# A change to a kernel

A Trainium2 kernel in raw Bass. Each change is traced through the code before it is run; then its result is given, and at the end why.

## The inputs

From the reference program:

~~~python
kernel_name = 'mk_decoder_preln_d2_seqx_r8_0bd736'
~~~

The reference program's inputs, by name, type and shape:

~~~text
x: float32 [16, 256, 128]
ctx_512: float32 [16, 64, 64]
L0_attn_in_proj_w: float32 [512, 128]
L0_attn_conv_w: float32 [256, 1, 4]
L0_attn_conv_b: float32 [256]
L0_attn_x_proj_w: float32 [40, 256]
L0_attn_dt_proj_w: float32 [256, 8]
L0_attn_dt_proj_b: float32 [256]
L0_attn_A_log: float32 [256, 16]
L0_attn_D: float32 [256]
L0_attn_out_proj_w: float32 [128, 256]
L0_attn_gate_w: float32 [8, 128]
L0_attn_w1: float32 [8, 512, 128]
L0_attn_w2: float32 [8, 128, 512]
L0_xattn_Wk: float32 [128, 128]
L0_xattn_bk: float32 [128]
L0_xattn_Wq: float32 [128, 128]
L0_xattn_bq: float32 [128]
L0_xattn_Wv: float32 [128, 128]
L0_xattn_bv: float32 [128]
L0_xattn_Wck: float32 [64, 128]
L0_xattn_bck: float32 [128]
L0_xattn_Wcq: float32 [128, 128]
L0_xattn_bcq: float32 [128]
L0_xattn_Wcv: float32 [64, 128]
L0_xattn_bcv: float32 [128]
L0_xattn_Wp: float32 [128, 128]
L0_xattn_bp: float32 [128]
L0_ffn_clip_x: float32 [1]
L0_ffn_clip_down: float32 [1]
L0_ffn_w_gate: float32 [352, 128]
L0_ffn_w_up: float32 [352, 128]
L0_ffn_w_down: float32 [128, 352]
L1_attn_w_in: float32 [128, 128]
L1_attn_w_out: float32 [128, 128]
L1_attn_w_gate: float32 [128, 128]
L1_attn_b_gate: float32 [128]
L1_attn_log_decay: float32 [64]
L1_attn_frequency: float32 [64]
L1_attn_coupling: float32 [4, 16, 16]
L1_attn_w_mlp1: float32 [512, 128]
L1_attn_b_mlp1: float32 [512]
L1_attn_w_mlp2: float32 [128, 512]
L1_attn_b_mlp2: float32 [128]
L1_attn_ln1_g: float32 [128]
L1_attn_ln1_b: float32 [128]
L1_attn_ln2_g: float32 [128]
L1_attn_ln2_b: float32 [128]
L1_xattn_ln1_g: float32 [128]
L1_xattn_ln1_b: float32 [128]
L1_xattn_ln2_g: float32 [128]
L1_xattn_ln2_b: float32 [128]
L1_xattn_a1_wq: float32 [16, 128, 32]
L1_xattn_a1_wk: float32 [16, 128, 32]
L1_xattn_a1_wv: float32 [16, 128, 32]
L1_xattn_a1_li1_w: float32 [512, 128]
L1_xattn_a1_li1_b: float32 [128]
L1_xattn_a1_lnx_g: float32 [128]
L1_xattn_a1_lnx_b: float32 [128]
L1_xattn_a1_lny_g: float32 [128]
L1_xattn_a1_lny_b: float32 [128]
L1_xattn_a1_ln3_g: float32 [128]
L1_xattn_a1_ln3_b: float32 [128]
L1_xattn_a1_li2_w: float32 [128, 512]
L1_xattn_a1_li2_b: float32 [512]
L1_xattn_a1_li3_w: float32 [512, 128]
L1_xattn_a1_li3_b: float32 [128]
L1_xattn_a2_wq: float32 [16, 128, 32]
L1_xattn_a2_wk: float32 [16, 64, 32]
L1_xattn_a2_wv: float32 [16, 64, 32]
L1_xattn_a2_li1_w: float32 [512, 128]
L1_xattn_a2_li1_b: float32 [128]
L1_xattn_a2_lnx_g: float32 [128]
L1_xattn_a2_lnx_b: float32 [128]
L1_xattn_a2_lny_g: float32 [64]
L1_xattn_a2_lny_b: float32 [64]
L1_xattn_a2_ln3_g: float32 [128]
L1_xattn_a2_ln3_b: float32 [128]
L1_xattn_a2_li2_w: float32 [128, 512]
L1_xattn_a2_li2_b: float32 [512]
L1_xattn_a2_li3_w: float32 [512, 128]
L1_xattn_a2_li3_b: float32 [128]
L1_ffn_Wr: float32 [8, 128]
L1_ffn_W1: float32 [8, 512, 128]
L1_ffn_W2: float32 [8, 128, 256]
~~~

## The kernel

This version passes the check below. Parts that the changes do not touch are left out, as marked.

~~~python
import itertools
import math
from contextlib import ExitStack
import concourse.bass as bass
from concourse import mybir
F32 = mybir.dt.float32
BF16 = mybir.dt.bfloat16
I32 = mybir.dt.int32
U32 = mybir.dt.uint32
ACT = mybir.ActivationFunctionType
ALU = mybir.AluOpType
AX_X = mybir.AxisListType.X
P = 128
NB, L = 16, 256
NT = NB * L // P
TB = L // P
C = 128
# ... lines 18 to 21 left out
def wait(eng, sem, value):
    if isinstance(value, int) and value <= 0:
        return
    eng.wait_ge(sem, value)
# ... lines 26 to 33 left out
class Steps:
# ... lines 35 to 38 left out
    def begin(self, turn):
        if isinstance(turn, int):
            if self.origin is None:
# ... lines 42 to 46 left out
        else:
            if self.origin is None:
# ... lines 49 to 73 left out
    def sb(self, name, shape, dt=F32):
        return self.ctx.enter_context(self.nc.sbuf_tensor(self.prefix + name, shape, dt))
# ... lines 76 to 153 left out
    def __init__(self, sc, ring=NT):
# ... lines 155 to 165 left out
def mamba(nc, xres, rt, ident, dram, mtag, store):
    NS, NP = 16, 8
    CH = 2 * NP
# ... lines 169 to 175 left out
    xs, _, filled = store
    first12, second, map_row, map_own, idx = rt.first, rt.second, rt.map_row, rt.map_own, rt.idx
    with ExitStack() as ctx:
        sc = Scope(nc, ctx, "s1_")
# ... lines 180 to 191 left out
        norm = Norm(sc, "n_", TB)
        stat = sc.sb("stat", [P, NT, 8])
        var = sc.sb("var", [P, NT, 1])
        nmean = sc.sb("nmean", [P, NT])
# ... lines 196 to 202 stand in the diff
        xnT = sc.sb("xnT", [P, TAPS - 1 + L])
        u = [sc.sb(f"u{s}", [P, 2, L]) for s in range(2)]
        sres = [sc.sb(f"sres{s}", [P, TB, 256]) for s in range(2)]
# ... lines 206 to 228 left out
        before = sc.sb("before", [P, P])
# ... lines 230 to 263 left out
        turnP, outP = resP[:, 0, :], endsP[:, 1, :].rearrange("p (g c) -> p g c", g=TB)
        names = ("weights", "zeroed", "setup", "step", "h_ready", "xn_ready", "rr_ready", "turned",
                 "xnT_ready", "projected", "u_ready", "u_used", "sres_ready", "dbl_ready", "dt_copied", "bct_ready",
                 "pool_step", "pre_ready", "mag_ready", "em_ready", "lg_ready", "pos_ready",
                 "delta_ready", "du_ready", "du_turned", "duT_ready", "wb_ready", "wb_act", "wb_vec", "decayed", "fed", "scanned", "c_ready", "prodded",
                 "summed", "gated", "y_turned", "yT_ready",
                 "out_ready", "oss_ready", "orr_ready", "x2_ready", "kept", "means", "shifts", "grown", "taps", "skips",
                 "consts", "rturned", "rowT_ready", "logits", "lgs_ready", "doubled", "chosen", "split", "shared", "ranked", "slotted",
                 "run_ready", "counted", "route_step")
        S = {n: sc.sem(n) for n in names}
# ... lines 274 to 297 left out
        def _(pool):
# ... lines 299 to 306 left out
            def front(t):
                pool.wait_ge(S["means"], 2 if t == 0 else 4)
                wait(pool, S["xn_ready"], t)
                nc.gpsimd.tensor_tensor(norm.rstd[:], rows(var, t), norm.power[:], ALU.pow).then_inc(norm.rstd_ready, 1)
                pool.wait_ge(norm.rstd_ready, t + 1)
                rstd = norm.rstd[:, :, 0]
                nc.gpsimd.tensor_tensor(shift[:], cols(nmean, t), rstd, ALU.mult).then_inc(S["shifts"], 1)
                st.do(nc.gpsimd.tensor_tensor(ss[:], rows(stat, t)[:, :, 7], rstd, ALU.mult))
                st.do(nc.gpsimd.tensor_tensor(ss[:], ss[:], rstd, ALU.mult))
                st.done(nc.gpsimd.tensor_tensor(rr[:], ss[:], norm.power[:, :, 0], ALU.pow))
                st.hold(spare)
                nc.gpsimd.tensor_scalar(rr[:], rr[:], 1e12 * math.sqrt(C), None, ALU.min).then_inc(S["rr_ready"], 1)
            def weigh(t, s, p):
                if p == 0:
                    pool.wait_ge(S["duT_ready"], t + 1)
                    pool.wait_ge(S["bct_ready"], t + 1)
                wait(pool, S["fed"], CH * (t - 1) + 2 * p + 2)
                for n in (2 * p,):
                    ins = nc.gpsimd.tensor_tensor(wb[:, n, :, :], duT[:], bct[s][:, :, n:n + 1].to_broadcast([P, TB, 256]), ALU.mult)
                ins.then_inc(S["wb_ready"], 1)
# ... lines 327 to 332 left out
            def grow(t):
                pool.wait_ge(S["h_ready"], t + 1)
                nc.gpsimd.tensor_tensor(rows(xres, t), rows(xres, t), h[:], ALU.add).then_inc(S["grown"], 1)
# ... lines 336 to 347 left out
                st.hold(spare)
                nc.gpsimd.tensor_scalar(orr[:], orr[:], 1e12, math.sqrt(C), ALU.min, ALU.mult).then_inc(S["orr_ready"], 1)
            front(0)
# ... lines 351 to 356 stand in the diff
            pool.iota(first12[:, :, C], pattern=[[1, NT]], base=0, channel_multiplier=NT, **exact).then_inc(S["consts"], 1)
            pool.iota(turn_w[:], pattern=[[0, E], [XW, CAP // XW]], base=0, channel_multiplier=0, **exact).then_inc(S["consts"], 1)
            pool.iota(tile_no[:], pattern=[[1, J], [0, E]], base=0, channel_multiplier=0, **exact).then_inc(S["consts"], 1)
# ... lines 360 to 366 left out
            def sets(lump, lo, hi):
                if lump == 0 and lo == 0:
                    pool.wait_ge(filled, 32 * BLANKS)
                pool.wait_ge(S["doubled"], 2 * lump + 2)
                pool.wait_ge(S["shared"], 2 * lump + 2)
                pool.wait_ge(S["slotted"], lump + 1)
                for i in range(lump * T + lo, lump * T + hi):
                    rt.send(nc, xs, i)
            for t in range(NB):
                s = t % 2
# ... lines 377 to 396 stand in the diff
                if t == NB - 1:
                    sets(lot, 2, T)
                elif lot is not None and k < 2:
                    sets(lot, 3 * k + 2, 3 * k + 3)
            root_out(NB - 1)
        @block.scalar
        def _(ac):
            def norm_in(t):
                ac.wait_ge(S["shifts"], t + 1)
                wait(ac, S["grown"], t)
                for g in range(TB):
                    ins = nc.scalar.activation(h[:, g, :], row2(xres, t, g), ACT.Identity, bias=shift[:, g:g + 1],
                                               scale=norm.rstd[:, g, :])
                ins.then_inc(S["h_ready"], 1)
            def unit(t, s):
# ... lines 412 to 420 stand in the diff
                wait(ac, S["orr_ready"], t)
                for g in range(TB):
                    ins = nc.scalar.activation(osq[:, g, :], outP[:, g, :], ACT.Square, accum_out=oss[:, g:g + 1])
                ins.then_inc(S["oss_ready"], 1)
            def store(t):
                ac.wait_ge(S["orr_ready"], t + 1)
                if routed(t + 1) is not None:
                    ac.wait_ge(S["slotted"], routed(t + 1) + 1)
                for g in range(TB):
                    ins = nc.scalar.activation(row2(first12, t, g)[:, 0:C], outP[:, g, :], ACT.Copy, scale=orr[:, g:g + 1])
                ins.then_inc(S["x2_ready"], 1)
# ... lines 432 to 438 left out
            def shares(lump):
# ... lines 440 to 444 left out
                for k in range(2):
                    nc.scalar.activation(first12[:, lump * T:lump * T + T, C + 1] if k == 0 else second[:, :, C + 1], apart[:], ACT.Sigmoid, scale=1.0 - 2.0 * k
                                         ).then_inc(S["shared"], 1)
            def turn_in(t):
                ac.wait_ge(S["turned"], t + 1)
                wait(ac, S["projected"], 2 * t)
                nc.scalar.activation(xnT[:, TAPS - 1:], turnP, ACT.Copy).then_inc(S["xnT_ready"], 1)
            def front(t, s):
                ac.wait_ge(S["projected"], 2 * t + 1)
                wait(ac, S["u_used"], t - 1)
                for c in range(2):
                    ins = nc.scalar.activation(u[s][:, c, :], xmP[:, c, :], ACT.Silu, bias=convb[:, c:c + 1])
                ins.then_inc(S["u_ready"], 1)
                ac.wait_ge(S["projected"], 2 * t + 2)
                wait(ac, S["gated"], t - 1)
                nc.scalar.activation(sres[s][:], gresP, ACT.Silu).then_inc(S["sres_ready"], 1)
            def steps_out(t, s):
                ac.wait_ge(S["dbl_ready"], t + 1)
                nc.scalar.activation(dtT[:], dtP, ACT.Copy).then_inc(S["dt_copied"], 1)
                wait(ac, S["c_ready"], NP * (t - 1))
                wait(ac, S["wb_ready"], NP * (t - 1))
                wait(ac, S["wb_vec"], NP // 2 * (t - 1))
                nc.scalar.activation(bct[s][:], bctP, ACT.Copy).then_inc(S["bct_ready"], 1)
            def soft(t):
                ac.wait_ge(S["pre_ready"], t + 1)
                wait(ac, S["delta_ready"], t)
                wait(ac, S["pos_ready"], t)
                for c in range(2):
                    nc.scalar.activation(mag[:, c, :], xmP[:, c, :], ACT.Abs, bias=dtb[:, c:c + 1]
                                         ).then_inc(S["mag_ready"], 1)
                ac.wait_ge(S["mag_ready"], 4 * t + 2)
                nc.scalar.activation(em[:], mag[:], ACT.Exp, scale=-1.0).then_inc(S["em_ready"], 1)
                for c in range(2):
                    nc.scalar.activation(pos[:, c, :], xmP[:, c, :], ACT.Relu, bias=dtb[:, c:c + 1]
                                         ).then_inc(S["mag_ready"], 1)
# ... lines 480 to 482 left out
            def weigh(t, s, p):
                ac.wait_ge(S["duT_ready"], t + 1)
                ac.wait_ge(S["bct_ready"], t + 1)
                wait(ac, S["fed"], CH * (t - 1) + 2 * p + 2)
                n = 2 * p + 1
                for g in range(TB):
                    ins = nc.scalar.activation(wb[:, n, g, :], duT[:, g, :], ACT.Copy, scale=bct[s][:, g, n:n + 1])
                ins.then_inc(S["wb_act"], 1)
            def decays(t, p):
                if p == 0:
                    ac.wait_ge(S["delta_ready"], t + 1)
                    if t == 0:
                        ac.wait_ge(S["setup"], 2)
                        ac.wait_ge(S["zeroed"], 3)
                for c in range(2):
                    wait(ac, S["scanned"], CH * (t - 1) + 2 * p + c + 1)
                    for n in (2 * p, 2 * p + 1):
                        ins = nc.scalar.activation(decay[c][:, n, 1:], delta[:, c, 1:], ACT.Exp, scale=aneg[:, c, n:n + 1])
                    ins.then_inc(S["decayed"], 1)
            def duT_in(t):
                ac.wait_ge(S["du_turned"], t + 1)
                wait(ac, S["wb_ready"], NP * t)
                wait(ac, S["wb_vec"], NP // 2 * t)
                nc.scalar.activation(duT[:], duTP, ACT.Copy).then_inc(S["duT_ready"], 1)
            def yT_in(t):
                ac.wait_ge(S["y_turned"], t + 1)
                wait(ac, S["out_ready"], t)
                nc.scalar.activation(yT[:], yTP[:], ACT.Copy).then_inc(S["yT_ready"], 1)
            norm_in(0)
            unit(0, 0)
            turn_in(0)
            ac.wait_ge(S["weights"], LOADED)
            front(0, 0)
# ... lines 516 to 554 stand in the diff
                if more:
                    logarithm(t + 1)
                if t >= 2:
                    gates_in(t - 2)
                if routed(t) is not None:
                    shares(routed(t))
            yT_in(NB - 1)
            for t in (NB - 2, NB - 1):
                if t == NB - 1:
                    size_out(t)
                store(t)
# ... lines 566 to 569 left out
        def _(pe):
            pe.wait_ge(S["zeroed"], 3)
            def feed(t, s, k):
# ... lines 573 to 575 left out
                pe.wait_ge(S["wb_ready"], NP * t + p + 1)
                if p % 2 == 1:
                    pe.wait_ge(S["wb_vec"], NP // 2 * t + p // 2 + 1)
                else:
                    pe.wait_ge(S["wb_act"], NP // 2 * t + p // 2 + 1)
# ... lines 581 to 585 left out
            def spread(t, s, p):
                wait(pe, S["prodded"], 2 * (NP * t + p))
# ... lines 588 to 602 left out
            def sums(t, s, p, c):
                pe.wait_ge(S["prodded"], 2 * (NP * t + p) + c + 1)
                r = (NP * t + p) % RING
                for a in range(2):
                    for g in range(TB):
                        ins = nc.tensor.matmul(ysumP[:, g, c * P:(c + 1) * P], state[r][:, c, a, g * P:(g + 1) * P], ident[:],
                                               start=False, stop=(p == NP - 1 and a == 1), is_transpose=True, skip_group_check=True)
                ins.then_inc(S["summed"], 1)
            def turn_in(t, s):
                pe.wait_ge(S["xn_ready"], t + 1)
# ... lines 613 to 619 stand in the diff
                    pe.wait_ge(S["xnT_ready"], t + 1)
                    if t == 0:
                        pe.wait_ge(S["weights"], LOADED)
                        pe.wait_ge(S["taps"], 1)
                    wait(pe, S["duT_ready"], t)
                for k in range(TAPS):
                    ins = nc.tensor.matmul(xmP[:, c, :], wtap[:, k, c * P:(c + 1) * P], xnT[:, k:k + L],
                                           start=(k == 0), stop=(k == TAPS - 1))
                if c == 1:
                    ins.then_inc(S["projected"], 1)
            def res_in(t, s):
                pe.wait_ge(S["xnT_ready"], t + 1)
                wait(pe, S["yT_ready"], t - 1)
                for g in range(TB):
                    ins = nc.tensor.matmul(gresP[:, g, :], xnT[:, TAPS - 1 + g * P:TAPS - 1 + (g + 1) * P], win[:, 256:512],
                                           start=True, stop=True)
                ins.then_inc(S["projected"], 1)
            def dbl_out(t, s):
                pe.wait_ge(S["u_ready"], t + 1)
                for c in range(2):
# ... lines 640 to 651 left out
            def turn_du(t):
                pe.wait_ge(S["mag_ready"], 4 * t + 4)
                pe.wait_ge(S["du_ready"], t + 1)
                for g in range(TB):
                    for c in range(2):
                        ins = nc.tensor.transpose(duTP[:, g, c * P:(c + 1) * P], du[:, c, g * P:(g + 1) * P], ident[:])
# ... lines 658 to 664 stand in the diff
                ins.then_inc(S["y_turned"], 1)
            def out(t):
                pe.wait_ge(S["yT_ready"], t + 1)
                for g in range(TB):
                    for c in range(2):
                        ins = nc.tensor.matmul(outP[:, g, :], yT[:, c, g * P:(g + 1) * P], wout[:, c, :],
# ... lines 671 to 694 left out
                                 skip_group_check=True).then_inc(S["ranked"], 1)
            def carry(t, s):
                wait(pe, S["x2_ready"], t)
                wait(pe, S["lgs_ready"], t if t == NB - 1 else t - 1)
# ... lines 699 to 705 stand in the diff
            conv_in(0, 0, 1)
# ... lines 707 to 712 stand in the diff
            feed(0, 0, 1)
            for t in range(NB):
                s = t % 2
                more = t < NB - 1
                for p in range(NP):
                    if p < NP - 1:
# ... lines 719 to 721 left out
                    elif t > 0:
                        sums(t - 1, 1 - s, NP - 1, 0)
# ... lines 724 to 726 left out
                    elif t > 0:
                        sums(t - 1, 1 - s, NP - 1, 1)
                    if p < NP - 1:
# ... lines 730 to 758 stand in the diff
                        if t >= 2:
                            gates(t - 2)
                        if more:
# ... lines 762 to 764 left out
            for c in range(2):
                sums(NB - 1, 1, NP - 1, c)
            turn_y(NB - 1, NB - 1)
# ... lines 768 to 777 left out
        def _(ve):
# ... lines 779 to 802 left out
            def scan(t, s, p, c):
                i = NP * t + p
# ... lines 805 to 810 left out
            def outputs(t, s, p, c):
                i = NP * t + p
# ... lines 813 to 816 left out
            def gate(t, s):
                ve.wait_ge(S["summed"], CH * (t + 1))
                ve.wait_ge(S["sres_ready"], t + 1)
# ... lines 820 to 851 left out
            def weigh(t, s, p):
                ve.wait_ge(S["duT_ready"], t + 1)
                ve.wait_ge(S["bct_ready"], t + 1)
                wait(ve, S["fed"], CH * (t - 1) + 2 * p + 2)
                n = 2 * p + 1
                for g in range(TB):
                    ins = nc.vector.tensor_scalar(wb[:, n, g, :], duT[:, g, :], bct[s][:, g, n:n + 1], None, ALU.mult)
                ins.then_inc(S["wb_vec"], 1)
            for t in range(NB):
                s = t % 2
                st.begin(t)
                weigh(t, s, 1)
                for p in range(NP):
# ... lines 865 to 870 left out
                    if p == 0 and routed(t) is not None:
                        choose(routed(t))
                    if p == 1 and t > 0 and routed(t - 1) is not None:
                        slots(routed(t - 1))
                    if p in (0, 2, 4):
                        weigh(t, s, p + 3)
# ... lines 877 to 900 left out
def mlp(nc, xres, ident, dram, tag, src, dst):
    G = 4
    N = NT // G
    W = G * P
    H = 4
    with ExitStack() as ctx:
        sc = Scope(nc, ctx, tag)
# ... lines 908 to 913 left out
        xn = [sc.sb(f"xn{s}", [P, G, C]) for s in range(2)]
# ... lines 915 to 917 left out
        turnP = sc.ps("turnP", [P, W])
        outP = [sc.ps(f"outP{s}", [P, G, C]) for s in range(2)]
        hidP = [sc.ps(f"hidP{s}", [P, W]) for s in range(4)]
        names = ("front_loaded", "loaded", "step", "tail_step", "xn_ready", "turned", "xT_ready", "hidden", "acted", "out", "out_used")
        S = {n: sc.sem(n) for n in names}
# ... lines 923 to 947 left out
        def _(ac):
            def turn_in(t, s):
                ac.wait_ge(S["turned"], t + 1)
                wait(ac, S["hidden"], (t - 1) * H)
                nc.scalar.activation(xT[s][:], turnP[:], ACT.Identity, scale=ln[:, 0:1], bias=ln[:, 1:2]
                                     ).then_inc(S["xT_ready"], 1)
            ac.wait_ge(S["front_loaded"], 32)
            turn_in(0, 0)
            ac.wait_ge(S["loaded"], 48)
            for t, s in groups(ac):
                if within(t, 1):
                    turn_in(t + 1, 1 - s)
# ... lines 960 to 964 left out
        def _(pe):
            pe.wait_ge(S["front_loaded"], 32)
            def turn(t, s):
                pe.wait_ge(S["xn_ready"], t + 1)
                wait(pe, S["xT_ready"], t)
                for g in range(G):
                    ins = nc.tensor.transpose(turnP[:, g * P:(g + 1) * P], xn[s][:, g, :], ident[:])
# ... lines 972 to 977 left out
            def out(t, s):
                wait(pe, S["out_used"], t - 1)
                pe.wait_ge(S["acted"], t * H + H)
                for g in range(G):
                    for c in range(H):
                        ins = nc.tensor.matmul(outP[s][:, g, :], act[s][:, c, g * P:g * P + P], w2[:, c, :], start=(c == 0),
# ... lines 984 to 995 left out
        def _(ve):
            st = Steps(ve, S["step"])
            def front(t, s):
                wait(ve, S["turned"], t - 1)
                norm.rows(nc, ve, st, t, lambda g: row(src, t, g), lambda g: xn[s][:, g, :])
                st.sync()
                nc.vector.tensor_copy(seen[:], xn[s][:, 0, 0:1]).then_inc(S["xn_ready"], 1)
# ... lines 1003 to 1006 left out
            def take(t, s):
                ve.wait_ge(S["out"], t + 1)
                st.sync()
                nc.vector.tensor_tensor(rows(dst, t), rows(dst, t), outP[s][:], ALU.add).then_inc(S["out_used"], 1)
            st.begin(0)
            front(0, 0)
            front(1, 1)
            ve.wait_ge(S["loaded"], 48)
            for t, s in groups(ve):
# ... lines 1016 to 1021 left out
                if within(t, 2):
                    front(t + 2, s)
            take(N - 1, (N - 1) % 2)
def mlp_route(nc, xres, ident, dram, tag, mtag, src, rt, store):
    G = 4
    N = NT // G
    W = G * P
# ... lines 1029 to 1033 left out
    xs, _, filled = store
    first, second, map_row, map_own, idx = rt.first, rt.second, rt.map_row, rt.map_own, rt.idx
    with ExitStack() as ctx:
        sc = Scope(nc, ctx, tag)
# ... lines 1038 to 1045 left out
        xn = [sc.sb(f"xn{s}", [P, G, C]) for s in range(2)]
# ... lines 1047 to 1052 left out
        before = sc.sb("before", [P, P])
# ... lines 1054 to 1074 left out
        turnP = sc.ps("turnP", [P, W])
        outP = [sc.ps(f"outP{s}", [P, G, C]) for s in range(2)]
# ... lines 1077 to 1080 left out
        S = {n: sc.sem(n) for n in names}
# ... lines 1082 to 1124 left out
        def _(ac):
            def turn_in(t):
                ac.wait_ge(S["turned"], t + 1)
                wait(ac, S["hidden"], (t - 1) * H)
                nc.scalar.activation(xT[t % 2][:], turnP[:], ACT.Identity, scale=ln[:, 0:1], bias=ln[:, 1:2]
                                     ).then_inc(S["xT_ready"], 1)
            ac.wait_ge(S["front_loaded"], 32)
            turn_in(0)
            ac.wait_ge(S["loaded"], 64)
            for t in range(N + 4):
# ... lines 1135 to 1139 left out
                if t + 1 < N:
                    turn_in(t + 1)
                if of(t, 2):
# ... lines 1143 to 1145 left out
                    nc.scalar.activation(rowT[r % 2][:].rearrange("p (g c) -> p g c", g=G), outP[r % 2][:], ACT.Copy
                                         ).then_inc(S["rowT_ready"], 1)
                    nc.scalar.activation(rows(second, r)[..., 0:C], rows(first, r)[..., 0:C], ACT.Copy).then_inc(S["doubled"], 1)
                if of(t, 4):
                    r = t - 4
                    ac.wait_ge(S["split"], r + 1)
                    for k in range(2):
                        nc.scalar.activation((first, second)[k][:, r * G:r * G + G, C + 1], apart[r % 2][:], ACT.Sigmoid, scale=1.0 - 2.0 * k
                                             ).then_inc(S["shared"], 1)
        @block.tensor
        def _(pe):
            pe.wait_ge(S["front_loaded"], 32)
            def turn(t):
                pe.wait_ge(S["xn_ready"], t + 1)
                wait(pe, S["xT_ready"], t)
                for g in range(G):
                    ins = nc.tensor.transpose(turnP[:, g * P:(g + 1) * P], xn[t % 2][:, g, :], ident[:])
# ... lines 1163 to 1168 left out
            def out(t):
# ... lines 1170 to 1172 left out
                for g in range(G):
                    for c in range(H):
                        ins = nc.tensor.matmul(outP[t % 2][:, g, :], act[t % 2][:, c, g * P:g * P + P], w2[:, c, :], start=(c == 0),
                                               stop=(c == H - 1))
                ins.then_inc(S["out"], 1)
            def rturn(r):
                pe.wait_ge(S["normed"], r + 1)
                for g in range(G):
                    ins = nc.tensor.transpose(outP[r % 2][:, g, :], first[:, r * G + g, 0:C], ident[:])
# ... lines 1182 to 1215 left out
        def _(ve):
# ... lines 1217 to 1220 left out
            def front(t):
                norm.scaled(nc, ve, st, t, lambda g: tile(src, t, g), lambda g: xn[t % 2][:, g, :])
                st.sync()
                nc.vector.tensor_copy(seen[:], xn[t % 2][:, 0, 0:1]).then_inc(S["xn_ready"], 1)
# ... lines 1225 to 1228 left out
            def take(t):
                ve.wait_ge(S["out"], t + 1)
                st.sync()
                nc.vector.tensor_tensor(rows(xres, t), rows(xres, t), outP[t % 2][:], ALU.add).then_inc(S["out_used"], 1)
# ... lines 1233 to 1257 left out
            for t in range(2):
                norm.stats(nc, ve, st, t, lambda g: tile(src, t, g))
                front(t)
# ... lines 1261 to 1263 left out
            for t in range(N + 4):
# ... lines 1265 to 1279 left out
                if t + 2 < N:
                    ve.wait_ge(S["turned"], t + 1)
                    front(t + 2)
# ... lines 1283 to 1300 left out
class Prepare:
    def __init__(self, nc, sc, src, hat, dst, affine, twice, add_to):
# ... lines 1303 to 1309 left out
        self.scale = [sc.sb(f"n_scale{k}", [P, TB]) for k in range(2)]
# ... lines 1311 to 1340 left out
    def roots(self, pool, st, b, k, free):
# ... lines 1342 to 1345 left out
        scale, shift = self.scale[k], self.shift[k]
        st.do(nc.gpsimd.tensor_tensor(self.vb[:], var, self.eps[:], ALU.add))
        if self.twice and k == 0:
# ... lines 1349 to 1353 left out
            st.do(nc.gpsimd.tensor_tensor(scale[:], self.ra[:], self.rb[:], ALU.mult))
        else:
            st.do(nc.gpsimd.tensor_tensor(scale[:], self.vb[:], self.half[:], ALU.pow))
        st.do(nc.gpsimd.tensor_tensor(shift[:], mean, scale[:], ALU.mult))
        nc.gpsimd.tensor_scalar(shift[:], shift[:], -1.0, None, ALU.mult).then_inc(self.factors[k], 1)
        pool.wait_ge(self.factors[k], b + 1)
    def scaled(self, ac, b, k, out, done):
# ... lines 1361 to 1363 left out
        for g in range(TB):
            ins = nc.scalar.activation(out(g), self.row(src, b, g), ACT.Identity, bias=self.shift[k][:, g:g + 1],
                                       scale=self.scale[k][:, g:g + 1])
# ... lines 1367 to 1369 left out
    def affinely(self, pool, st, b):
# ... lines 1371 to 1376 left out
        if self.add_to is not None:
            pool.wait_ge(self.affined, b + 1)
            st.do(nc.gpsimd.tensor_tensor(self.rows(self.add_to, b), self.rows(self.add_to, b), mine, ALU.add))
def attend_self(nc, ident, dram, tag, hat, base, dst, kind, D, ln, bias, src, affine=None, twice=False):
# ... lines 1381 to 1391 left out
    with ExitStack() as ctx:
        sc = Scope(nc, ctx, tag)
# ... lines 1394 to 1431 left out
        S = {n: sc.sem(n) for n in names}
# ... lines 1433 to 1541 left out
        def _(ac):
# ... lines 1543 to 1553 left out
            if bias:
                nc.scalar.activation(bqs[:], bq[:], ACT.Copy, scale=SCALE).then_inc(S["bias_ready"], 1)
                for i in range(2):
                    nc.scalar.activation(bvw[i][:], ident[:], ACT.Identity, scale=0.0, bias=bv[:, i:i + 1]
# ... lines 1558 to 1561 left out
            def take(n, b, s):
# ... lines 1563 to 1565 left out
                if n == "T":
                    wait(ac, made["K1"], b)
                    if ln:
                        nc.scalar.activation(xqT[:], itemP[:, 0:L], ACT.Identity, scale=lnw[:, 0:1], bias=lnw[:, 1:2])
                        ins = nc.scalar.activation(xkT[:], itemP[:, 0:L], ACT.Identity, scale=lnw[:, 2:3], bias=lnw[:, 3:4])
                    else:
                        ins = nc.scalar.activation(xqT[:], itemP[:, 0:L], ACT.Copy)
                elif n in ("Q0", "Q1"):
# ... lines 1574 to 1576 left out
                    if bias:
                        for c in range(2):
                            ins = nc.scalar.activation(q[:, i + c, :], itemP[:, c * L:c * L + L], ACT.Identity, scale=SCALE, bias=bqs[:, i + c:i + c + 1])
                    else:
                        ins = nc.scalar.activation(q[:, i:i + 2, :].rearrange("p c l -> p (c l)"), itemP[:], ACT.Copy, scale=SCALE)
                elif n in ("K0", "K1"):
# ... lines 1583 to 1590 left out
                elif WIDE:
# ... lines 1592 to 1611 left out
            def o_take(t, c):
# ... lines 1613 to 1616 left out
                elif c == 3:
# ... lines 1618 to 1639 left out
        def _(pe):
# ... lines 1641 to 1644 left out
            def make(n, b, s):
# ... lines 1646 to 1660 left out
                elif n in ("Q0", "Q1"):
                    for c in range(2):
                        ins = nc.tensor.matmul(itemP[:, c * L:c * L + L], wq[:, 2 * int(n[1]) + c, :], xqT[:], start=True, stop=True)
                elif n in ("K0", "K1"):
                    for c in range(2):
                        ins = nc.tensor.matmul(itemP[:, c * L:c * L + L], wk[:, 2 * int(n[1]) + c, :], xkT[:], start=True, stop=True)
                elif n in ("V0", "V1"):
# ... lines 1668 to 1670 left out
                elif n in ("R0", "R1"):
# ... lines 1672 to 1713 left out
            def pv(t, s, quad):
# ... lines 1715 to 1719 left out
                elif quad == 0:
# ... lines 1721 to 1836 left out
def attend_cross(nc, ident, dram, tag, hat, base, dst, D, ln, bias, ctx_ln, affine=None, add_to=None):
# ... lines 1838 to 1846 left out
    with ExitStack() as ctx:
        sc = Scope(nc, ctx, tag)
# ... lines 1849 to 1885 left out
        names = ["loaded", "biased", "sel_ready", "zeroed", "bias_ready", "cstep", "step", "pool_step", "staged", "scores", "maxed",
                 "subbed", "exped", "turned", "probT_ready", "pv", "densed", "o_out", "recip", "expanded", "yT_mm", "yT_ready",
# ... lines 1888 to 1891 left out
        S = {n: sc.sem(n) for n in names}
# ... lines 1893 to 1933 left out
        def _(pool):
# ... lines 1935 to 1963 left out
            pool.wait_ge(S["yT_ready"], 2)
# ... lines 1965 to 2000 left out
            for t, s in batches(pool):
                st.begin(t)
                more = not (known(t) and t + 2 >= NB)
                if not (known(t) and t == 0):
                    expand(t - 1)
                if affine and more:
# ... lines 2007 to 2009 left out
                if more:
# ... lines 2011 to 2015 left out
        def _(ac):
# ... lines 2017 to 2023 left out
            if bias:
                nc.scalar.activation(bqs[:], bq[:], ACT.Copy, scale=SCALE).then_inc(S["bias_ready"], 1)
                ac.wait_ge(S["bias_ready"], 1)
            ac.wait_ge(S["zeroed"], 2)
            for i, half in enumerate((itemA, itemB)):
                ac.wait_ge(S["yT_mm"], i + 1)
                kw = dict(scale=cln[:, 0:1], bias=cln[:, 1:2]) if ctx_ln else {}
                nc.scalar.activation(yT[:, 512 * i:512 * i + 512], half[0:64, :], ACT.Identity, **kw
                                     ).then_inc(S["yT_ready"], 1)
            def take(n, b, s):
# ... lines 2034 to 2036 left out
                if n == "T":
                    wait(ac, made[QL], b)
                    if ln:
                        ins = nc.scalar.activation(xqT[:], itemA[:, 0:L], ACT.Identity, scale=lnw[:, 0:1], bias=lnw[:, 1:2])
                    else:
                        ins = nc.scalar.activation(xqT[:], itemA[:, 0:L], ACT.Copy)
                elif n in ("Q0", "Q1"):
                    wait(ac, S["scores"], (b - 1) * U)
                    i = 2 * int(n[1])
                    if bias:
                        ins = nc.scalar.activation(q[s][:, 0, :], itemB[:, 0:L], ACT.Identity, scale=SCALE, bias=bqs[:, 0:1])
                    else:
                        ins = nc.scalar.activation(q[s][:, i:i + 2, :].rearrange("p c l -> p (c l)"), itemB[:], ACT.Copy, scale=SCALE)
                elif n == "K":
# ... lines 2051 to 2077 left out
            def o_take(t, s, u):
# ... lines 2079 to 2082 left out
                elif u == 3:
# ... lines 2084 to 2108 left out
        def _(pe):
# ... lines 2110 to 2116 left out
            pe.wait_ge(S["yT_ready"], 2)
            def make(n, b, s):
# ... lines 2119 to 2128 left out
                elif n in ("Q0", "Q1"):
                    for i, c in enumerate((2 * int(n[1]), 2 * int(n[1]) + 1) if WIDE else (0,)):
                        ins = nc.tensor.matmul(itemB[:, i * L:i * L + L], wq[:, c, :], xqT[:], start=True, stop=True)
                elif n == "K":
# ... lines 2133 to 2135 left out
                elif n == "V":
                    pe.wait_ge(S["y_ready"], b + 1)
                    ins = nc.tensor.matmul(itemA[:, 0:OC], y[s][:].rearrange("p a k -> p (a k)"), wv[:], start=True, stop=True)
                elif n in ("R0", "R1"):
# ... lines 2140 to 2169 left out
            def pv(t, s, u):
# ... lines 2171 to 2176 left out
                elif u == 0:
# ... lines 2178 to 2328 left out
def stage3(nc, xres, ident, dram, w):
# ... lines 2330 to 2336 left out
    W = G * P
# ... lines 2338 to 2344 left out
    with ExitStack() as ctx:
        sc = Scope(nc, ctx, "s3_")
# ... lines 2347 to 2368 left out
        xn = sc.sb("xn", [P, NT, C])
# ... lines 2370 to 2374 left out
        scale = sc.sb("scale", [P, 2])
# ... lines 2376 to 2386 left out
        turnP = [sc.ps(f"turnP{s}", [P, 2 * W], BF16) for s in range(2)]
        outP = [gateP[:, s, :] for s in range(2)]
# ... lines 2389 to 2391 left out
        S = {n: sc.sem(n) for n in names}
# ... lines 2393 to 2444 left out
        def _(ac):
            nc.scalar.activation(ident16[:], ident[:], ACT.Copy).then_inc(S["id16"], 1)
            for q in range(NQ):
                ac.wait_ge(S["shifts"], q + 1)
                for i in range(q * Q, q * Q + Q):
                    ins = nc.scalar.activation(xn[:, i, :], xres[:, i, :], ACT.Identity, bias=shift[:, i:i + 1],
                                               scale=rstd[:, i:i + 1])
# ... lines 2452 to 2457 left out
            nc.scalar.activation(wguT[:].rearrange("p a c f -> p (a c f)"), turnP[0][:, 0:2 * NC * P], ACT.Copy
                                 ).then_inc(S["wT"], 1)
            ac.wait_ge(S["w_turned"], 2)
            for c in range(NC):
                ins = nc.scalar.activation(wdT[0:MC[c], c, :], turnP[1][0:MC[c], c * P:(c + 1) * P], ACT.Copy)
# ... lines 2463 to 2465 left out
            def turn_in(t):
                ac.wait_ge(S["turned"], t + 1)
                nc.scalar.activation(cols(xqT[:], t), turnP[t % 2][:, 0:W], ACT.Copy).then_inc(S["xqT_ready"], 1)
            turn_in(0)
            for t in range(N):
                if t + 1 < N:
                    turn_in(t + 1)
                for c, m in enumerate(MC):
                    ac.wait_ge(S["gate"], t * NC + c + 1)
                    wait(ac, S["hid_ready"], (t - 1) * NC + c + 1)
                    nc.scalar.activation(silu[0:m, c, :], gateP[0:m, c, :], ACT.Silu, scale=guscale[0:m, c:c + 1]
# ... lines 2477 to 2486 left out
        def _(pe):
            pe.wait_ge(S["id16"], 1)
            pe.wait_ge(S["w_q"], 1)
            for a in range(2):
                for c in range(NC):
                    ins = nc.tensor.transpose(turnP[0][:, (a * NC + c) * P:(a * NC + c + 1) * P], wguq[:, a, c, :], ident16[:])
            ins.then_inc(S["w_turned"], 1)
            for c, m in enumerate(MC):
                ins = nc.tensor.transpose(turnP[1][0:m, c * P:(c + 1) * P], wdq[:, c * P:c * P + m], ident16[:])
# ... lines 2496 to 2528 left out
        def _(ve):
# ... lines 2530 to 2600 left out
            for q in range(N // 2):
# ... lines 2602 to 2604 left out
                for t in (2 * q, 2 * q + 1):
                    nc.vector.tensor_scalar(rows(xq, t), rows(xn, t), -ROUND, None, ALU.add).then_inc(S["xq_ready"], 1)
# ... lines 2607 to 2659 left out
def stage4(nc, xres, ident, dram, waves):
# ... lines 2661 to 2663 left out
    W = G * P
# ... lines 2665 to 2669 left out
    with ExitStack() as ctx:
        sc = Scope(nc, ctx, "s4_")
# ... lines 2672 to 2696 left out
        xn = [sc.sb(f"xn{s}", [P, G, C]) for s in range(2)]
# ... lines 2698 to 2705 left out
        turnP = sc.ps("turnP", [P, W])
        hP = sc.ps("hP", [P, W])
        outP = sc.ps("outP", [P, W])
# ... lines 2709 to 2718 left out
        S = {n: sc.sem(n) for n in names}
# ... lines 2720 to 2775 left out
        def _(ac):
            ac.wait_ge(S["ln_loaded"], 16)
            def turn_in(t):
                ac.wait_ge(S["turned"], t + 1)
                wait(ac, S["gate_mm"], t - 1)
                nc.scalar.activation(xT[t % 2][:], turns_to[t % 2][:], ACT.Identity, scale=ln[:, 0:1], bias=ln[:, 1:2]
                                     ).then_inc(S["xT_ready"], 1)
# ... lines 2783 to 2792 left out
            nc.scalar.activation(weff[:], turnP[0:K, 0:2 * C].rearrange("k (a c) -> k a c", a=2), ACT.Copy).then_inc(S["weff_ready"], 1)
# ... lines 2794 to 2924 left out
        def _(ve):
# ... lines 2926 to 2938 left out
            def scaled(t):
# ... lines 2940 to 2946 left out
                nc.vector.tensor_copy(seen[:], xn[s][:, 0, 0:1]).then_inc(S["xn_ready"], 1)
            def kept(t):
# ... lines 2949 to 2964 left out
            def front(t):
                mine = rows(xres, t)
                ve.wait_ge(S["h_mm"], t + 1)
                rest.do(nc.vector.tensor_tensor(gh[:], tiled(hP), rows(gate, t), ALU.mult))
                nc.vector.tensor_tensor(x1[:], gh[:], rows(x0, t), ALU.add).then_inc(S["x1_ready"], 1)
                ve.wait_ge(S["x1_ready"], t + 1)
                stats(rest, 0, lambda g: x1[:, g, :], S["var2_ready"])
                rest.do(nc.vector.tensor_tensor(mine, mine, x1[:], ALU.add))
                rest.done(nc.vector.tensor_tensor(mine, mine, b2[:].unsqueeze(1).to_broadcast([P, G, C]), ALU.add))
            def scaled2(t):
# ... lines 2975 to 2980 left out
                nc.vector.tensor_copy(seen[:], xn[s][:, 0, 0:1]).then_inc(S["n2_ready"], 1)
            def take(t):
                ve.wait_ge(S["out"], t + 1)
                rest.sync()
                nc.vector.tensor_tensor(rows(xres, t), rows(xres, t), tiled(outP), ALU.add).then_inc(S["out_used"], 1)
# ... lines 2986 to 3025 left out
def sparse(nc, xres, ident, dram, tag, glu, store, src=None, rt=None, final=None):
# ... lines 3027 to 3033 left out
    W = R * P
# ... lines 3035 to 3037 left out
    with ExitStack() as ctx:
        sc = Scope(nc, ctx, tag)
# ... lines 3040 to 3048 left out
            before = sc.sb("before", [P, P])
# ... lines 3050 to 3086 left out
        turnP = [sc.ps(f"turnP{s}", [P, G * P]) for s in range(2)]
# ... lines 3088 to 3093 left out
        S = {n: sc.sem(n) for n in names}
# ... lines 3095 to 3187 left out
        def _(ve):
            st = Steps(ve, S["step"])
            def front(t):
                if src is None:
                    norm.rows(nc, ve, st, t, lambda g: rows(xres, t, g), lambda g: rows(row[:, 0], t, g)[..., 0:C])
                else:
                    for g in range(G):
                        st.done(nc.vector.tensor_copy(rows(row[:, 0], t, g)[..., 0:C], rows(src, t, g)))
                st.sync()
                nc.vector.tensor_copy(count[:, 0:1], ends[:, 0:1]).then_inc(S["normed"], 1)
# ... lines 3198 to 3252 left out
            def turn_in(j, s, q):
                ve.wait_ge(S["xT_turned"], j + 1)
                wait(ve, S["hidden"], j - 1)
                nc.vector.tensor_copy(xT[s % 2][:], turnP[s % 2][:, 0:W]).then_inc(S["xT_ready"], 1)
# ... lines 3257 to 3262 left out
            def scale(j, s, q):
# ... lines 3264 to 3301 left out
        def _(ac):
            for j in turns(ac, 0 if rt else N // 2):
                for s in range(2):
# ... lines 3305 to 3307 left out
                    nc.scalar.activation(xnT[s][:], turnP[s][:], ACT.Copy).then_inc(S["xnT_ready"], 1)
# ... lines 3309 to 3327 left out
        def route(pe):
            pe.wait_ge(S["weights"], 16)
            for t in range(N):
                s = t % 2
                pe.wait_ge(S["normed"], t + 1)
                wait(pe, S["xnT_ready"], t - 1)
# ... lines 3334 to 3336 left out
                pe.wait_ge(S["xnT_ready"], t + 1)
# ... lines 3338 to 3381 left out
        sc = Scope(nc, ctx, "s5_")
# ... lines 3383 to 3414 left out
        sc = Scope(nc, ctx, "")
        xres = sc.sb("xres", [P, NT, C])
        ident = sc.sb("ident", [P, P])
# ... lines 3418 to 3455 left out
~~~

## The check

Each version is built for the chip and then run in the instruction-level simulator with its race detector on. The run must end, and the outputs must be finite and agree with the reference within bounds. A version can fail by a data race, a semaphore race, a deadlock, NaN or inf, wrong values, a read of memory that it has not written, or a refusal by the build. The simulator fills memory that was never written with NaN and refuses most reads of bytes that still belong to an earlier tile.

## Change 1, to the kernel above

~~~diff
--- before.py
+++ after.py
@@ -196,7 +196,7 @@
         dd = sc.sb("dd", [P, 2, P])
         cell = sc.sb("cell", [P, 2])
         h = sc.sb("h", [P, TB, C])
-        xn = [sc.sb(f"xn{r}", [P, TB, C]) for r in range(3)]
+        xn = [sc.sb(f"xn{r}", [P, TB, C]) for r in range(4)]
         shift = sc.sb("shift", [P, TB])
         ss = sc.sb("ss", [P, TB])
         rr = sc.sb("rr", [P, TB])
@@ -351,6 +351,7 @@
             grow(0)
             front(1)
             lost_part(0)
+            grow(1)
             steps_in(0, 0)
             exact = dict(allow_small_or_imprecise_dtypes=True)
             pool.iota(col[:], pattern=[[0, T], [1, E]], base=0, channel_multiplier=0, **exact).then_inc(S["consts"], 1)
@@ -377,20 +378,19 @@
                 more = t < NB - 1
                 st.begin(t)
                 lot, k = ((t - 7) // 4, (t - 7) % 4) if t >= 7 else (None, 0)
-                for p in range(4):
-                    weigh(t, s, p)
-                if more:
-                    grow(t + 1)
-                for p in range(4, 6):
-                    weigh(t, s, p)
-                if lot is not None and k < 3:
-                    sets(lot, 3 * k, 3 * k + 2)
-                for p in range(6, NP):
+                for p in range(3):
                     weigh(t, s, p)
                 if t + 2 < NB:
                     front(t + 2)
+                for p in range(3, NP):
+                    weigh(t, s, p)
                 if more:
                     lost_part(t + 1)
+                if t + 2 < NB:
+                    grow(t + 2)
+                if lot is not None and k < 3:
+                    sets(lot, 3 * k, 3 * k + 2)
+                if more:
                     steps_in(t + 1, 1 - s)
                 if t > 0:
                     root_out(t - 1)
@@ -412,9 +412,9 @@
                 ac.wait_ge(S["rr_ready"], t + 1)
                 ac.wait_ge(S["h_ready"], t + 1)
                 wait(ac, S["turned"], t - 1)
-                wait(ac, S["kept"], t - 2)
+                wait(ac, S["kept"], t - 3)
                 for g in range(TB):
-                    ins = nc.scalar.activation(xn[t % 3][:, g, :], h[:, g, :], ACT.Copy, scale=rr[:, g:g + 1])
+                    ins = nc.scalar.activation(xn[t % 4][:, g, :], h[:, g, :], ACT.Copy, scale=rr[:, g:g + 1])
                 ins.then_inc(S["xn_ready"], 1)
             def size_out(t):
                 ac.wait_ge(S["out_ready"], t + 1)
@@ -516,39 +516,42 @@
             nc.scalar.activation(aneg[:], alog[:], ACT.Exp).then_inc(S["setup"], 1)
             steps_out(0, 0)
             soft(0)
+            norm_in(1)
+            unit(1, 1)
             logarithm(0)
+            turn_in(1)
             for t in range(NB):
                 s = t % 2
                 more = t < NB - 1
                 decays(t, 0)
                 duT_in(t)
                 weigh(t, s, 0)
-                if more:
-                    norm_in(t + 1)
                 decays(t, 1)
-                if more:
-                    unit(t + 1, 1 - s)
                 weigh(t, s, 2)
                 decays(t, 2)
                 if more:
-                    turn_in(t + 1)
+                    front(t + 1, 1 - s)
                 decays(t, 3)
                 weigh(t, s, 4)
-                if t >= 2:
-                    store(t - 2)
+                if more:
+                    steps_out(t + 1, 1 - s)
+                decays(t, 4)
+                weigh(t, s, 6)
+                if more:
+                    soft(t + 1)
                 if t >= 1:
                     yT_in(t - 1)
-                decays(t, 4)
-                weigh(t, s, 6)
                 decays(t, 5)
-                if more:
-                    front(t + 1, 1 - s)
-                    steps_out(t + 1, 1 - s)
+                if t + 2 < NB:
+                    norm_in(t + 2)
+                    unit(t + 2, s)
                 decays(t, 6)
                 if t >= 1:
                     size_out(t - 1)
-                if more:
-                    soft(t + 1)
+                if t + 2 < NB:
+                    turn_in(t + 2)
+                if t >= 2:
+                    store(t - 2)
                 decays(t, 7)
                 if t >= 2:
                     rows_in(t - 2)
@@ -613,7 +616,7 @@
                 wait(pe, S["yT_ready"], t - 2)
                 wait(pe, S["sres_ready"], t)
                 for g in range(TB):
-                    ins = nc.tensor.transpose(turnP[:, g * P:(g + 1) * P], xn[t % 3][:, g, :], ident[:])
+                    ins = nc.tensor.transpose(turnP[:, g * P:(g + 1) * P], xn[t % 4][:, g, :], ident[:])
                 ins.then_inc(S["turned"], 1)
             def conv_in(t, s, c):
                 if c == 0:
@@ -658,7 +661,7 @@
                 ins.then_inc(S["du_turned"], 1)
             def turn_y(t, above):
                 pe.wait_ge(S["gated"], t + 1)
-                pe.wait_ge(S["xnT_ready"], above + 1)
+                pe.wait_ge(S["sres_ready"], above + 1)
                 for c in range(2):
                     for g in range(TB):
                         ins = nc.tensor.transpose(yTP[:, c, g * P:(g + 1) * P], yg[:, g, c * P:(c + 1) * P], ident[:])
@@ -699,7 +702,7 @@
                 if routed(t) is not None:
                     pe.wait_ge(S["slotted"], routed(t) + 1)
                 for g in range(TB):
-                    ins = nc.tensor.matmul(outP[:, g, :], ident[:], xn[t % 3][:, g, :], start=(g == 0), stop=False)
+                    ins = nc.tensor.matmul(outP[:, g, :], ident[:], xn[t % 4][:, g, :], start=(g == 0), stop=False)
                 ins.then_inc(S["kept"], 1)
             turn_in(0, 0)
             conv_in(0, 0, 0)
@@ -707,6 +710,7 @@
             res_in(0, 0)
             dbl_out(0, 0)
             pre_out(0, 0)
+            turn_in(1, 1)
             turn_du(0)
             pe.wait_ge(S["skips"], 1)
             feed(0, 0, 0)
@@ -730,29 +734,30 @@
                         feed(t, s, 2 * p + 3)
                     if p == 0:
                         if more:
-                            turn_in(t + 1, 1 - s)
+                            conv_in(t + 1, 1 - s, 0)
                         skip(t, s)
                         if t > 0 and routed(t - 1) is not None:
                             ranks(routed(t - 1))
                     elif p == 1:
                         if more:
-                            conv_in(t + 1, 1 - s, 0)
-                        if t > 0:
-                            turn_y(t - 1, min(t + 1, NB - 1))
+                            conv_in(t + 1, 1 - s, 1)
                     elif p == 2:
-                        if more:
-                            conv_in(t + 1, 1 - s, 1)
-                    elif p == 3:
                         if more:
                             res_in(t + 1, 1 - s)
                             dbl_out(t + 1, 1 - s)
-                    elif p == 4:
+                    elif p == 3:
                         if more:
                             pre_out(t + 1, 1 - s)
+                        if t > 0:
+                            turn_y(t - 1, min(t + 1, NB - 1))
+                    elif p == 4:
                         if t > 0:
                             carry(t - 1, 1 - s)
                             out(t - 1)
                     elif p == 5:
+                        if t + 2 < NB:
+                            turn_in(t + 2, s)
+                    elif p == 6:
                         if t >= 2:
                             turn_rows(t - 2)
                     elif p == 7:
~~~

### Trace

1. Hunks in order.
 - Hunk 1: `xn` ring goes from 3 to 4 buffers of [P, TB, C] in SBUF.
 - Hunk 2: Pool prologue gains `grow(1)` between `lost_part(0)` and `steps_in(0, 0)`; touches `xres`, `h`, `grown`.
 - Hunk 3: Pool loop reorders `weigh`, `front(t + 2)`, `lost_part(t + 1)`, `sets`; `grow(t + 1)` becomes `grow(t + 2)`.
 - Hunk 4: ACT `unit` writes `xn[t % 4]` and waits `kept` at t - 3.
 - Hunk 5: ACT runs `norm_in`, `unit`, `turn_in` one batch further ahead, and moves `front`, `steps_out`, `soft`, `yT_in`, `store`.
 - Hunk 6: PE `turn_in` reads `xn[t % 4]` into `turnP`.
 - Hunk 7: `turn_y` waits `sres_ready` at above + 1 instead of `xnT_ready`.
 - Hunk 8: `carry` reads `xn[t % 4]`.
 - Hunk 9: PE prologue gains `turn_in(1, 1)`.
 - Hunk 10: PE loop moves `conv_in` to p 0 and 1, `res_in`/`dbl_out` to p 2, `pre_out` and `turn_y(t - 1)` to p 3, `turn_in(t + 2)` to p 5, `turn_rows` to p 6.

2. Hunk 1 space. Each `xn` buffer is TB * C * 4 = 2 * 128 * 4 = 1024 bytes per partition, so growth is 1 KiB. The total cannot be formed from the printed lines, and the growth is small.

3. Hunks 1, 4, 6, 8: is the ring reused too early? `unit(4)` writes slot 0, last used by batch 0. It waits `kept` at 1, which `carry(0)` raises with its final matmul, and `turned` at 3, which covers the transpose of batch 0. `unit(15)` writes slot 3, held by batch 11, and waits `kept` 12. The indices agree in the writer and both readers, so the lines `wait(ac, S["kept"], t - 3)` and `wait(ac, S["turned"], t - 1)` order the reuse.

4. Hunk 2: does the prologue stall?
 - Pool `grow(1)` waits `h_ready` 2, raised by ACT `norm_in(1)`.
 - `norm_in(1)` waits `shifts` 2, from Pool `front(1)` issued earlier, and `grown` 1, from `grow(0)`, earlier still.
 - ACT reaches `norm_in(1)` after `soft(0)`, which waits `pre_ready` 1 from PE `pre_out(0, 0)`, issued before PE's new `turn_in(1, 1)`.
 - `front(1)` waits `xn_ready` 1 from `unit(0, 0)`, first on ACT.
 The body of `lost_part` is left out, so its own waits are not seen. On the printed lines there is no cycle here.

5. Hunk 9: PE `turn_in(1, 1)` waits `xn_ready` 2, from ACT `unit(1, 1)`, and `sres_ready` 1, from `front(0, 0)`. `unit(1, 1)` waits `rr_ready` 2, `h_ready` 2 and `turned` 0 (skipped). All are produced before. ACT `turn_in(1)` then waits `turned` 2 and `projected` 2; `conv_in(0)` and `res_in(0, 0)` gave 2 increments. Overwriting `xnT` is therefore ordered after both its readers of batch 0.

6. Hunk 10, trip t = 0. p 0 and 1: `conv_in(1, 1, c)` waits `xnT_ready` 2 (met by ACT `turn_in(1)`) and `duT_ready` 1. The latter comes from ACT `duT_in(0)`, near the head of ACT's trip 0, needing `du_turned` 1 from `turn_du(0)` in the PE prologue. p 2: `res_in(1, 1)` runs
 `wait(pe, S["yT_ready"], t - 1)` with t = 1, value 0, which `wait` skips. p 3: `pre_out(1, 1)`; `turn_y` is guarded by `if t > 0`. p 5: `turn_in(2, 0)` waits `xn_ready` 3, `yT_ready` 0 (skipped) and `sres_ready` 2. ACT makes `sres_ready` 2 in `front(1, 1)`, after `projected` 4, and `unit(2, 0)` in the same trip waits `turned` 1. Trip 0 has no printed obstacle.

7. Hunk 10, trip t = 1. At p 2 PE issues `res_in(2, 0)`. That function is outside every hunk and keeps `wait(pe, S["yT_ready"], t - 1)`, now value 1. Who raises `yT_ready` to 1? Only ACT `yT_in(0)`, through `.then_inc(S["yT_ready"], 1)`. It begins with `ac.wait_ge(S["y_turned"], t + 1)`, value 1. `y_turned` is raised only by `turn_y`. The call `turn_y(0, 2)` stands in trip 1 at p 3: `if t > 0: turn_y(t - 1, min(t + 1, NB - 1))`, behind p 2 in the same PE stream.

8. Could another call of `turn_y` come first? Before the change it stood at p 1, ahead of `res_in` at p 3; that call is the one removed. The only other printed call is `turn_y(NB - 1, NB - 1)` after the loop. The omitted lines near p 0 to p 2 sit among the `spread`, `sums` and `feed` branches, and the passing version already had its one call per trip. A duplicate there would also have broken the one-per-batch count of `y_turned`. So PE stops at `res_in(2, 0)` waiting for `yT_ready` 1, while the instruction leading to it lies later on PE. A wait blocks the engine's own instruction stream; the Trainium skill's architecture page says each engine has its own stream and program counter and that engines synchronize only through semaphores, so nothing lets PE skip to p 3.

9. Is the wait really unsatisfied at that moment, rather than counted loosely? In the old order, trip 1 reached `turn_y(0, 2)` at p 1, ACT did `yT_in(0)`, and `yT_ready` was 1 by p 3. In the new order `yT_ready` is 0 after trip 0, since ACT's `yT_in(t - 1)` is under `if t >= 1`. The value 1 cannot appear, on any schedule.

10. Hunk 7 strengthens the cycle: `turn_y(0, 2)` waits `sres_ready` 3, which needs `projected` 6, hence `res_in(2, 0)`. So `turn_y` is deliberately placed after `res_in`, yet `res_in` still waits for the copy that follows that same `turn_y`.

11. Remaining places. Pool in trip 0 runs `front(2)` after three `weigh` calls; it waits `xn_ready` 2, already produced by `unit(1, 1)`. `grow(2)` after `lost_part(1)` waits `h_ready` 3, from ACT `norm_in(2)`, which needs `shifts` 3 and `grown` 2. Both are earlier on Pool, so this closes. `store(t - 2)` moved later on ACT, but no trip with t >= 2 completes on PE, so its effect is never reached.

12. Weighing. Ring reuse, the prologue and trip 0 hold on the printed lines. The certain fault is the wait in `res_in(2, 0)` at trip 1, p 2, against `turn_y(0, 2)` at p 3. The forecast is a hang: PE waits for `yT_ready` 1, ACT waits for `y_turned` 1 in `yT_in(0)`, and the other engines drain behind them.

Verdict before the run: it deadlocks (chance of passing: 3 in 100).

### Result

The version deadlocked.

~~~text
DeadlockException: Deadlock detected!
simulate(): machine quiescent with 39 timeline(s) still parked — deadlock:
  Core 0: ACT waits for PE, PE waits for ACT.
  Core 0: ACT is stuck at I-1330 (EventSemaphore, just before kernel.py:460
~~~

## Trying a fix

Step 7's cycle: ACT at line 460, the `sres` activation, is likely in `front(2, 0)`, needing `projected` 6; `res_in(2, 0)` needs `yT_ready` 1. Repair: require batch t - 2. Same slip in trip 2: `size_out(1)` precedes `store(0)`, while `out(1)` follows `carry(1)`, which needs `x2_ready` 1.

~~~diff
--- before.py
+++ after.py
@@ -547,10 +547,10 @@
                     unit(t + 2, s)
                 decays(t, 6)
+                if t >= 2:
+                    store(t - 2)
                 if t >= 1:
                     size_out(t - 1)
                 if t + 2 < NB:
                     turn_in(t + 2)
-                if t >= 2:
-                    store(t - 2)
                 decays(t, 7)
                 if t >= 2:
@@ -633,5 +633,5 @@
             def res_in(t, s):
                 pe.wait_ge(S["xnT_ready"], t + 1)
-                wait(pe, S["yT_ready"], t - 1)
+                wait(pe, S["yT_ready"], t - 2)
                 for g in range(TB):
                     ins = nc.tensor.matmul(gresP[:, g, :], xnT[:, TAPS - 1 + g * P:TAPS - 1 + (g + 1) * P], win[:, 256:512],
~~~

`res_in(2, 0)` now skips its wait, so `sres_ready` reaches 3 and `turn_y(0, 2)` can follow. The next `turn_y` comes only after that `res_in` and its `sres` copy, so the looser count still covers earlier readers. With `store(t - 2)` ahead of `size_out(t - 1)`, `carry(t - 1)` gets its `x2_ready`. The left-out bodies of `lost_part`, `dbl_out` and `turn_rows` may hide another stall or a PSUM overlap, but a pass is more likely. Chance of passing: 77 in 100.

The patched version passed the check.

The run confirms that the two edits together let the program end with right values; it tests neither alone, and the patched version was not run on a chip. The patch cures both cycles. Only the first was met by a run; the second is read from the code, and the line by which `out` raises `out_ready` is left out. The try's "require batch t - 2" is wrong: the count `t - 2` asks for `yT_in(t - 3)`. `turn_in` already makes PE wait for the same `yT_ready` count, so the new `t - 2` adds no order. It gives up only the place of `store(t - 2)` after `size_out` and `turn_in`. Which bytes `gresP` and `yTP` share is left out, so the safety of the lower count rests on the passing run and on that wait in `turn_in`. The "likely" place in `front` rests on left-out lines counted by their markers.

## Why change 1 failed

The rule comes from the code: a wait must not need something that stands later on its own stream, directly or by way of another engine. It holds for both cycles, the second being `carry` against `store` and `size_out`.

Before the change, `turn_y(t - 1)` at p 1 preceded `res_in(t + 1)` at p 3, and `store(t - 2)` preceded `size_out(t - 1)` on ACT. Per the Trainium skill's page on debugging hangs, unsatisfiable semaphore waits hang a kernel, so a chip would hang too.

The trace in hindsight. The forecast of a hang was right. Steps 7 to 9 decided it. Step 12 is false in "ACT waits for `y_turned` 1 in `yT_in(0)`": in trip 1 `front(2, 0)` comes before `yT_in(0)`, so ACT parks in `front`, as the message's place suggests. Step 10 had already found that dependence. Step 11 set `store(t - 2)` aside as unreached and so did not trace the second cycle on trip 2; the patched version does not have it. Step 8 leaned on left-out lines for there being no other `turn_y` call, and step 4 left `lost_part` unseen; the message names only ACT and PE, and the patched version passed with those lines as they were. Step 4 also calls `unit(0, 0)` first on ACT, while `norm_in(0)` precedes it there, which does not change the result.

To carry over. When calls are reordered on one engine's stream, recheck the waits inside the moved functions and the waits elsewhere that need an increment which they raise, such as `carry`'s wait for `store`. Follow each semaphore to its producer, through the waits ahead of that producer on its own stream, and see that the chain never needs something issued after the wait on the wait's own stream.
